# A change to a kernel

A Trainium2 kernel in raw Bass. Each change is traced through the code before it is run; then its result is given, and at the end why.

## The inputs

From the reference program:

~~~python
kernel_name = 'mk_xattn_ffn_d1_seqx_r8_2cee23'
~~~

The reference program's inputs, by name, type and shape:

~~~text
x: float32 [128, 64, 128]
ctx_1024: float32 [128, 64, 128]
mask_BxS2_bk0: bool [128, 64]
L0_xattn_Wq: float32 [128, 128]
L0_xattn_bq: float32 [128]
L0_xattn_Wk: float32 [128, 128]
L0_xattn_bk: float32 [128]
L0_xattn_Wv: float32 [128, 128]
L0_xattn_bv: float32 [128]
L0_xattn_Wo: float32 [128, 128]
L0_xattn_bo: float32 [128]
L0_ffn_wg1: float32 [128, 32]
L0_ffn_bg1: float32 [32]
L0_ffn_wg2: float32 [32, 8]
L0_ffn_w_in: float32 [8, 128, 256]
L0_ffn_w_out: float32 [8, 256, 128]
~~~

## The kernel

This version passes the check below. Parts that the changes do not touch are left out, as marked.

~~~python
import math
from contextlib import ExitStack
import numpy as np
import concourse.bass as bass
from concourse import mybir
F32 = mybir.dt.float32
F16 = mybir.dt.float16
U8 = mybir.dt.uint8
U32 = mybir.dt.uint32
ALU = mybir.AluOpType
ACT = mybir.ActivationFunctionType
AX = mybir.AxisListType.X
P = 128
B, L, D = 128, 64, 128
H = 16
DH = D // H
HH = H // 2
E, HID, G = 8, 256, 32
N = B * L
NT = N // P
U = 4
NS = NT // U
# ... lines 23 to 27 left out
VB = 32
J = H // 2
KTOP = 2
PAIRS = [(a, b) for a in range(E) for b in range(a + 1, E)]
NP = len(PAIRS)
# ... lines 33 to 53 stand in the diff
    half = D // 2
    periods = np.float32(1.0) / np.float32(10000.0) ** (np.arange(half, dtype=np.float32) / np.float32(half))
    angles = np.arange(L, dtype=np.float32)[:, None] * periods[None, :].astype(np.float32)
    return np.stack([np.sin(angles), np.cos(angles)], axis=-1).reshape(L, D).astype(np.float32)
def build(nc, x, ctxT, mask, wqT, bq, wkT, bk, wvT, bv, woT, bo, wg1, bg1, wg2, w_in, w_out, out):
    pe_c = nc.inline_tensor(np.ascontiguousarray(position_encodings().T), name="pe_t")
    ident_c = nc.inline_tensor(np.eye(P, dtype=np.float32), name="ident")
# ... lines 61 to 70 left out
    ones_c = nc.inline_tensor(ones_cols, name="value_ones")
    tri_c = nc.inline_tensor((np.arange(P)[:, None] < np.arange(P)[None, :]).astype(np.float16), name="before")
# ... lines 73 to 84 stand in the diff
    fields = {k: np.broadcast_to(np.asarray(v, np.float32), (P, np.shape(v)[-1])) for k, v in fields.items()}
    ends = np.cumsum([v.shape[1] for v in fields.values()])
# ... lines 87 to 93 stand in the diff
    pad_c = nc.inline_tensor(padding, name="padding_rows")
    rows_d = nc.dram_tensor("routed_rows", [ROWS, RW], F32, kind="Internal").ap()
    x_r = x.rearrange("(t p) d -> p t d", p=P)
    with ExitStack() as ctx:
        def sb(name, shape, dt=F32):
            return ctx.enter_context(nc.sbuf_tensor(name, shape, dt))
        def sem(name):
            return ctx.enter_context(nc.semaphore(name))
        bank = [ctx.enter_context(nc.psum_tensor(f"bank{i}", [P, 512], F32)) for i in range(4)]
        W0, W1, XB, YB = bank
        S2, PT2 = (ctx.enter_context(nc.psum_tensor(n, [P, 1024], F32)) for n in ("scores", "probs_t"))
        SA, SB, PTA, PTB = S2[:, 0:512], S2[:, 512:1024], PT2[:, 0:512], PT2[:, 512:1024]
# ... lines 106 to 110 left out
        bvb_s, cvec = sb("bvb_s", [P, P]), sb("cvec", [P, D])
        pe_s, ident = sb("pe_s", [P, L]), sb("ident_s", [P, P])
        causal = sb("causal_s", [P, L])
        ones_s = sb("ones_s", [P, 2 * VB])
# ... lines 115 to 123 stand in the diff
        negmask = sb("negmask", [P, 2, 2 * U, L], F16)
        spread_s = sb("spread_s", [P, P], F16)
        stat1, mv1, rstd1 = sb("stat1", [P, U, 6]), sb("mv1", [P, U, 2]), sb("rstd1", [P, U])
        xn = sb("xn", [P, U, D])
# ... lines 128 to 142 left out
        rows = sb("rows", [P, RR, U, RW])
# ... lines 144 to 160 left out
        s_scat = [sem(f"rows_scattered{i}") for i in range(RR)]
        s_w = sem("weights_in")
        s_x, s_cx, s_m = ([sem(f"{n}{i}") for i in range(RING)] for n in ("x_loaded", "ctx_loaded", "mask_loaded"))
# ... lines 164 to 171 left out
        s_kx = [sem(f"keys_spread{i}") for i in range(2)]
        KXD = 16 * 2 * HH
        s_wg2z = sem("wg2_zeroed")
        s_w2, s_w3 = sem("attention_constants_in"), sem("routing_constants_in")
# ... lines 176 to 187 stand in the diff
        xb = sb("xb", [P, RX, RW])
        xbT = sb("xbT", [P, RH, BLK])
        hb = sb("hb", [P, RH, 4, BLK])
        gtmp, gate = sb("gtmp", [P, 2, E]), sb("gate", [P, RH, 2])
# ... lines 192 to 219 stand in the diff
            @block.sync
            def _(sp):
# ... lines 222 to 228 stand in the diff
                def spread_keys(par):
                    for h in range(H):
                        rows_of_head = slice(h * DH, (h + 1) * DH)
                        sp.dma_start(kx[rows_of_head, par, h % HH, :], kT[rows_of_head, par, :]
# ... lines 233 to 264 left out
                def body(s, i, par):
                    for u in range(U):
# ... lines 267 to 270 left out
                        if u == 3 and s < NS - 2:
                            sp.wait_ge(s_kev, s + 3)
                            sp.wait_ge(s_sc, 4 * s + 4)
# ... lines 274 to 298 stand in the diff
            @block.tensor
            def _(pe):
                def t_x(s):
                    pe.wait_ge(s_xn, s + 1)
                    for u in range(U):
                        last = nc.tensor.transpose(W0[:, u * P:(u + 1) * P], xn[:, u, :], ident[:, :])
                    last.then_inc(s_xt, 1)
# ... lines 306 to 363 left out
                def project_o(t):
                    if t:
                        pe.wait_ge(s_res, t)
                    pe.wait_ge(s_norm, t + 1)
                    nc.tensor.matmul(YB[:, 0:P], onT[:, t % 2, :], wo_s[:, :], start=True, stop=True).then_inc(s_y, 1)
# ... lines 369 to 384 left out
                def transpose_rows(r):
                    pe.wait_ge(s_xn2, r + 1)
                    for u in range(U):
                        last = nc.tensor.transpose(W1[:, u * P:(u + 1) * P], rows[:, r % RR, u, 0:D], ident[:, :])
                    last.then_inc(s_rt, 1)
                def gate_hidden(r):
                    pe.wait_ge(s_rte, r + 1)
                    for u in range(U):
                        last = nc.tensor.matmul(W1[u * G:(u + 1) * G, 0:P], wg1_s[:, :], xt2[:, u * P:(u + 1) * P],
                                                start=True, stop=True)
                    last.then_inc(s_rg, 1)
                def gate_logits(r):
                    pe.wait_ge(s_rge, r + 1)
                    nc.tensor.matmul(YB[:, 256:256 + U * E], hid_s[:, :], wg2_s[:, :, :].rearrange("p u e -> p (u e)"),
                                     start=True, stop=True).then_inc(s_rl, 1)
                def rank_tokens(r):
                    pe.wait_ge(s_sel, r + 1)
                    o, n = 288, 288 + U * NP
                    nc.tensor.matmul(YB[:, o:n], tri_s[:, :], sel16[:, :, :].rearrange("p u e -> p (u e)"),
                                     start=True, stop=False, skip_group_check=True)
                    for k in range(1, U):
                        nc.tensor.matmul(YB[:, o + k * NP:n], ones16[:, :],
                                         sel16[:, 0:U - k, :].rearrange("p u e -> p (u e)"),
                                         start=False, stop=False, skip_group_check=True)
                    for u in range(U):
# ... lines 410 to 415 stand in the diff
                        before = u or runs(s, 1)
# ... lines 417 to 432 left out
                        if u == 0 and runs(s, 2):
                            if runs(s, 0, NS - 2):
                                pe.wait_ge(s_kev, s + 2)
# ... lines 436 to 441 stand in the diff
                        if before:
                            if u > 1 or runs(s, 1):
                                pe.wait_ge(s_res, t - 1)
                            if u == 2 and runs(s, 2):
                                pe.wait_ge(s_lsh, s - 1)
                            if u == 0 and runs(s, 3):
                                pe.wait_ge(s_pch, CNT * (s - 3) + 2)
                            if u == 1 and runs(s, 2):
                                gate_logits(s - 2)
                            if u == 3 and runs(s, 2):
                                rank_tokens(s - 2)
                            project_o(t - 1)
                        if u == 0 and runs(s, 2):
# ... lines 455 to 481 stand in the diff
                        skip_runtime_bounds_check_because="made on the chip, zero and one for blocks that hold no rows")
                    return values
                def transposes(b):
                    pe.wait_ge(s_xb[b % RX], 16 * (b // RX + 1))
                    if b > 1:
                        pe.wait_ge(s_bte, b - 1)
                    nc.tensor.transpose(TBK[b % 2][:, 0:BLK], xb[:, b % RX, 0:D], ident[:, :]).then_inc(s_bt, 1)
                def up(b):
# ... lines 490 to 493 left out
                    for j in range(2):
                        for c in range(2):
                            last = nc.tensor.matmul(UBK[b % 2][:, (2 * j + c) * BLK:(2 * j + c + 1) * BLK],
# ... lines 497 to 499 left out
                def down(b, experts):
# ... lines 501 to 503 left out
                    for j in range(2):
                        for c in range(2):
                            last = nc.tensor.matmul(DBK[b % 2][:, j * D:(j + 1) * D], hb[:, b % RH, 2 * j + c, :],
                                                    wo[:, bass.ds(experts[j], 1), c, :].rearrange("p e d -> p (e d)"),
# ... lines 508 to 517 stand in the diff
                    for b in range(first, first + n):
                        if b + 1 < NB:
                            up(b + 1)
# ... lines 521 to 526 stand in the diff
                    act.wait_ge(s_k, s + 1)
                    nc.scalar.activation(kT[:, par, :], W1[:, :], ACT.Identity, bias=bk_s[:, :]).then_inc(s_kev, 1)
# ... lines 529 to 532 left out
                def v_evac(s):
# ... lines 534 to 537 left out
                    for b in range(2):
                        for p in range(2):
                            o = b * VB + p * DH
                            last = nc.scalar.activation(vx[p * 64:p * 64 + 64, s % 2, :, :, o:o + DH],
# ... lines 542 to 552 left out
                    act.dma_start(dst, src).then_inc(s_w2, 16)
# ... lines 554 to 560 stand in the diff
                    act.wait_ge(s_r2, r + 1)
                    for u in range(U):
                        last = nc.scalar.activation(rows[:, r % RR, u, 0:D], rows[:, r % RR, u, X1:X1 + D], ACT.Identity,
                                                    bias=shift2[:, u:u + 1], scale=rstd2[:, u:u + 1])
                    last = nc.scalar.activation(rows[:, r % RR, :, TOK], token_rows[:, r * U:(r + 1) * U], ACT.Copy)
                    last.then_inc(s_xn2, 1)
# ... lines 567 to 578 left out
                def xt2_evac(r):
                    act.wait_ge(s_rt, r + 1)
                    nc.scalar.activation(xt2[:, :], W1[:, :], ACT.Copy).then_inc(s_rte, 1)
                def gate_gelu(r):
                    act.wait_ge(s_rg, r + 1)
                    if runs(r, 1):
                        act.wait_ge(s_rl, r)
                    nc.scalar.activation(hid_s[:, :], W1[:, 0:P], ACT.Gelu, bias=bg1_s[:, :]).then_inc(s_rge, 1)
                def gate_exp(r):
                    act.wait_ge(s_lsh, r + 1)
                    nc.scalar.activation(ex[:, :, :], lg[:, :, :], ACT.Exp).then_inc(s_rex, 1)
                def body(s, i, par):
                    for u in range(U):
# ... lines 592 to 613 left out
                        if u == 3 and runs(s, 1):
                            ln2_norm(s - 1)
                for s in range(NS):
# ... lines 617 to 629 stand in the diff
                        act.wait_ge(s_dn, b - RH + 1)
# ... lines 631 to 637 stand in the diff
                        skip_runtime_bounds_check_because="made on the chip, zero and one for blocks that hold no rows")
                    return values
                def copy_w_in(b, experts):
                    if b >= RH:
                        act.wait_ge(s_up, b - RH + 1)
                    for j in range(2):
                        nc.scalar.copy(wi[:, b % RH, j, :],
# ... lines 645 to 656 stand in the diff
            @block.vector
            def _(dve):
# ... lines 659 to 665 stand in the diff
                        last = nc.vector.bn_aggr(mv1[:, u, :], stat1[:, u, :])
                    last.then_inc(s_stat, 1)
# ... lines 668 to 686 left out
                def normalise(t):
                    if t > 1:
                        dve.wait_ge(s_y, t - 1)
                    dve.wait_ge(s_pv, t + 1)
                    nc.vector.reciprocal(rden[:, :], XB[:, P:2 * P]).then_inc(s_rden, 1)
                    dve.wait_ge(s_rden, t + 1)
                    nc.vector.tensor_tensor(onT[:, t % 2, :], XB[:, 0:P], rden[:, :], ALU.mult).then_inc(s_norm, 1)
                def residual(t):
                    dve.wait_ge(s_y, t + 1)
                    dve.wait_ge(s_xres, t // U + 1)
# ... lines 697 to 703 stand in the diff
                    for u in range(U):
                        last = nc.vector.bn_stats(stat2[:, u, :], rows[:, r % RR, u, X1:X1 + D])
                    last.then_inc(s_st2, 1)
                def ln2_variance():
                    for u in range(U):
                        last = nc.vector.bn_aggr(mv2[:, u, :], stat2[:, u, :])
                    last.then_inc(s_mv2, 1)
# ... lines 711 to 721 left out
                    def link(n, ins):
                        ins.then_inc(s_ch, 1)
                        dve.wait_ge(s_ch, r * CH + n)
# ... lines 725 to 752 left out
                def count_tokens(r):
                    dve.wait_ge(s_rank, r + 1)
                    run = run_s[:, :]
                    nc.vector.tensor_tensor(rank[:, :, :], YB[:, 288:288 + U * NP].rearrange("p (u e) -> p u e", e=NP),
                                            run.unsqueeze(1).broadcast_to([P, U, NP]), ALU.add
                                            ).then_inc(s_pch, 1)
                    dve.wait_ge(s_pch, CNT * r + 1)
                    nc.vector.tensor_tensor(run, YB[:, 288 + U * NP:288 + (U + 1) * NP], run, ALU.add
                                            ).then_inc(s_pch, 1)
                def positions(r):
                    dve.wait_ge(s_pch, CNT * r + 2)
                    nc.vector.tensor_tensor(rank[:, :, :], rank[:, :, :], sel16[:, :, :], ALU.mult).then_inc(s_pch, 1)
                    dve.wait_ge(s_pch, CNT * r + 3)
# ... lines 766 to 816 stand in the diff
                nc.vector.memset(two_largest[:, :, :], -2.0).then_inc(s_two, 1)
                nc.vector.memset(cum[:, :, :], 0.0).then_inc(s_cum, 1)
# ... lines 819 to 822 left out
                nc.vector.tensor_scalar(bq_scaled[:, :], bq_s[:, :], SCALE, None, ALU.mult).then_inc(s_bqs, 1)
# ... lines 824 to 838 left out
                def body(s, i, par):
                    for u in range(U):
# ... lines 841 to 849 left out
                        if u == 0 and runs(s, 3):
                            dve.wait_ge(s_y, t - 1)
                            count_tokens(s - 3)
                        if u == 2 and runs(s, 2):
                            dve.wait_ge(s_y, t - 1)
# ... lines 855 to 860 stand in the diff
                            ln1_variance()
# ... lines 862 to 885 left out
                        if u == 3 and runs(s, 2):
# ... lines 887 to 914 stand in the diff
                        dve.wait_ge(s_up, b - RH + 1)
# ... lines 916 to 921 stand in the diff
                        dve.wait_ge(s_yb, b - RH + 1)
                    if b >= RY:
                        dve.wait_ge(s_ysc[b % RY], 16 * (b // RY))
                    nc.vector.tensor_tensor(gtmp[:, :, :],
                                            xb[:, b % RX, GATE:GATE + E].unsqueeze(1).broadcast_to([P, 2, E]),
                                            expert_oh[:, b, :, :], ALU.mult).then_inc(s_gm, 1)
                    nc.vector.tensor_copy(token_row[:, b % RY:b % RY + 1], xb[:, b % RX, TOK:TOK + 1]).then_inc(s_tok, 1)
                    dve.wait_ge(s_gm, b + 1)
                    nc.vector.reduce_sum(gate[:, b % RH, :], gtmp[:, :, :], AX).then_inc(s_gt, 1)
                def gated(b):
# ... lines 932 to 937 left out
                    nc.vector.scalar_tensor_tensor(out=yb[:, b % RY, :], in0=DBK[b % 2][:, D:2 * D],
                                                   scalar=gate[:, b % RH, 1:2], in1=part[:, b % 2, :],
                                                   op0=ALU.mult, op1=ALU.add).then_inc(s_yb, 1)
                xbT_evac(0)
                xbT_evac(1)
                for b in range(NB):
                    pick_gates(b)
# ... lines 945 to 950 stand in the diff
                    pool.wait_ge(s_cx[s % RING], 16 * (s // RING + 1))
                    if s:
                        pool.wait_ge(s_k, s)
                    nc.gpsimd.tensor_tensor(ctx_k[:, :].rearrange("p (b k) -> p b k", k=L),
                                            ctx_in[:, s % RING, :].rearrange("p (b k) -> p b k", k=L), pe_s[:, :].unsqueeze(1).broadcast_to([P, 2 * U, L]),
                                            ALU.add).then_inc(s_cp, 1)
                def rstd_1(s):
# ... lines 958 to 960 left out
                    nc.gpsimd.tensor_tensor(var1[:, :], mv1[:, :, 1], eps_s[:, :], ALU.add).then_inc(s_va1, 1)
                    nc.gpsimd.tensor_tensor(shift1[:, :], mv1[:, :, 0], minus_one[:, :], ALU.mult).then_inc(s_va1, 1)
                    pool.wait_ge(s_va1, 3 * s + 2)
                    nc.gpsimd.tensor_tensor(rstd1[:, :], var1[:, :], minus_half[:, :], ALU.pow).then_inc(s_va1, 1)
                    pool.wait_ge(s_va1, 3 * s + 3)
# ... lines 966 to 972 stand in the diff
                nc.gpsimd.memset(eps_s[:, :], EPS).then_inc(s_mh, 1)
# ... lines 974 to 996 left out
                def rows_complete(r):
                    pool.wait_ge(s_gate, r + 1)
                    pool.wait_ge(s_xn2, r + 1)
                    pool.wait_ge(s_pos, r + 1)
                def scatter_rows(r, tiles):
                    for u in tiles:
                        nc.gpsimd.indirect_dma_start(
                            out=rows_d, out_offset=bass.IndirectOffsetOnAxis(ap=pos[:, r % RR, u:u + 1], axis=0),
                            in_=rows[:, r % RR, u, :], in_offset=None).then_inc(s_scat[r % RR], 16)
                def body(s, i, par):
                    for u in range(U):
                        if u == 0:
                            if runs(s, 3):
                                rows_complete(s - 3)
                                scatter_rows(s - 3, (0,))
                        if u == 1:
# ... lines 1013 to 1019 stand in the diff
                                residual_bias(s + 1)
# ... lines 1021 to 1034 stand in the diff
                def scatter_out(b):
                    pool.wait_ge(s_tok, b + 1)
                    pool.wait_ge(s_yb, b + 1)
                    nc.gpsimd.indirect_dma_start(
                        out=out, out_offset=bass.IndirectOffsetOnAxis(ap=token_row[:, b % RY:b % RY + 1], axis=0),
                        in_=yb[:, b % RY, :], in_offset=None, bounds_check=N - 1, oob_is_err=False
                        ).then_inc(s_ysc[b % RY], 16)
                rows_complete(NS - 3)
# ... lines 1043 to 1052 stand in the diff
    import concourse.bacc as bacc
    from concourse.bass_utils import run_bass_kernel_spmd
# ... lines 1055 to 1071 left out
    ins = [nc.dram_tensor(n, a.shape, mybir.dt.from_np(a.dtype), kind="ExternalInput").ap() for n, a in arrays.items()]
# ... lines 1073 to 1076 left out
~~~

## The check

Each version is built for the chip and then run in the instruction-level simulator with its race detector on. The run must end, and the outputs must be finite and agree with the reference within bounds. A version can fail by a data race, a semaphore race, a deadlock, NaN or inf, wrong values, a read of memory that it has not written, or a refusal by the build. The simulator fills memory that was never written with NaN and refuses most reads of bytes that still belong to an earlier tile.

## Change 1, to the kernel above

~~~diff
--- before.py
+++ after.py
@@ -33,21 +33,28 @@
 BLK = P
 REG = N + BLK
 NB = (N + NP * (BLK - 1)) // BLK
-assert NB <= P
+EARLY = 13
+NA = 24
+assert NB <= P and NA * BLK <= EARLY * U * P - NP * (BLK - 1)
+PART_OF = (0, NA)
+NBS = (NA, NB - NA)
 IDLE_AT = NP * REG
 ROWS = IDLE_AT + BLK
 X1, GATE, TOK = D, 2 * D, 2 * D + E
 RW = 2 * D + E + 1
-ROUND = float(1 << 23)
+ROUND = float(3 << 22)
 CH = 9
 CNT = 4
 RING = 5
 RR = 4
+RR_X = 6
 GB = 4
-GROUPS = [(b, min(GB, NB - b)) for b in range(0, NB, GB)]
-RX = 8
+GROUPS = [(p, b, min(GB, PART_OF[p] + NBS[p] - b)) for p in range(2) for b in range(PART_OF[p], PART_OF[p] + NBS[p], GB)]
+PADS_BEFORE = (4, 5)
+RX = 10
 RH = 3
-RY = 6
+RY = 10
+SCATTER_AT = (4, 12)
 SHIFTS = (1, 2, 4, 8, 16)
 LEAD = SHIFTS[-1]
 def position_encodings():
@@ -73,12 +80,12 @@
     first_of, second_of = (np.array([q[i] for q in PAIRS], np.float32) for i in range(2))
     tile_no, row_no = np.arange(NT)[None, :], np.arange(P)[:, None]
     fields = {
-        "region": np.arange(NP) * REG,
         "experts": np.arange(E),
         "bits": 2 ** np.arange(E),
         "codes": 2 ** first_of + 2 ** second_of,
         "to_next": np.concatenate([np.diff(first_of, append=0.0), np.diff(second_of, append=1.0)]),
         "base": np.stack([BLK * np.arange(P), np.zeros(P), np.ones(P)], axis=1),
+        "first": np.arange(NP + 1) * REG,
         "row": row_no,
         "token": tile_no * P + row_no,
     }
@@ -87,7 +94,7 @@
     place = {k: slice(int(e) - v.shape[1], int(e)) for (k, v), e in zip(fields.items(), ends)}
     NR = int(ends[-1])
     routing_c = nc.inline_tensor(np.ascontiguousarray(np.concatenate(list(fields.values()), axis=1)), name="routing")
-    region_c = nc.inline_tensor(np.ascontiguousarray(fields["region"]), name="region_starts")
+    region_c = nc.inline_tensor(np.ascontiguousarray(fields["first"][:, 0:NP]), name="region_starts")
     next_c = nc.inline_tensor(np.ascontiguousarray(fields["to_next"]), name="expert_steps")
     padding = np.zeros((BLK, RW), np.float32)
     padding[:, TOK] = N + np.arange(BLK)
@@ -115,9 +122,9 @@
         wg1_s, bg1_s, wg2_s = sb("wg1_s", [D, G]), sb("bg1_s", [P, 1]), sb("wg2_s", [P, U, E])
         tri_s, ones16 = sb("tri_s", [P, P], F16), sb("ones16", [P, P], F16)
         run_s, routing = sb("run_s", [P, NP]), sb("routing_s", [P, NR])
-        region_s, experts_s, bits, codes, base, row_no, token_rows = (
-            routing[:, place[k]] for k in ("region", "experts", "bits", "codes", "base", "row", "token"))
-        x_all = sb("x_all", [P, NT, D])
+        experts_s, bits, codes, base, row_no, token_rows, first_row = (
+            routing[:, place[k]] for k in ("experts", "bits", "codes", "base", "row", "token", "first"))
+        x_in = sb("x_in", [P, RR_X, U, D])
         ctx_in = sb("ctx_in", [P, RING, U * P])
         mask_in = sb("mask_in", [P, RING, 2 * U, L], U8)
         ctx_k = sb("ctx_k", [P, U * P])
@@ -176,12 +183,13 @@
         NW, NW2, NW3 = 6, 7, 5 + 2 * U
         count, blocks_f = sb("count", [P, NP]), sb("blocks_f", [P, 2, NP])
         cum = sb("cum", [P, 2, LEAD + NP])
+        apart, taken, used = sb("apart", [P, NP]), sb("taken", [P, NP + 1]), sb("used", [P, NP])
         tails = sb("tails", [P, NP], U32)
         past = sb("past", [P, NP])
         to_next, moved = sb("to_next", [P, 3, NP]), sb("moved", [P, 3, NP])
         of_block = sb("of_block", [P, 3])
         spread_out = sb("spread_out", [P, 3, P])
-        row_table, expert_table = sb("row_table", [P, P], U32), sb("expert_table", [P, P, 2], U32)
+        row_table, expert_table = sb("row_table", [P, NB], U32), sb("expert_table", [P, NB, 2], U32)
         expert_oh = sb("expert_oh", [P, NB, 2, E])
         wi_all, wo = sb("wi_all", [P, E, HID]), sb("wo", [P, E, 2, D])
         wi = sb("wi", [P, RH, 2, HID])
@@ -192,28 +200,17 @@
         part = sb("part", [P, 2, D])
         yb = sb("yb", [P, RY, D])
         token_row = sb("token_row", [P, RY], U32)
-        s_tab, s_spread, s_tabp, s_tabd, s_wo, s_cum, s_tails, s_pad = (sem(n) for n in (
-            "table_chain", "table_spread", "table_in_psum", "tables_ready", "expert_weights_in", "cum_zeroed",
+        s_tab, s_of, s_used, s_spread, s_tabp, s_tabd, s_wo, s_cum, s_tails, s_pad = (sem(n) for n in (
+            "table_chain", "bins_found", "first_part_taken", "table_spread", "table_in_psum", "tables_ready", "expert_weights_in", "cum_zeroed",
             "tails_ready", "padding_stored"))
         s_xb = [sem(f"rows_loaded{i}") for i in range(RX)]
         s_wi = sem("w_in_copied")
         s_ysc = [sem(f"out_rows_scattered{i}") for i in range(RY)]
         s_tok, s_part = (sem(n) for n in ("token_rows_ready", "first_expert_added"))
-        PAD_SP, PAD_ACT = range(0, NP // 2), range(NP // 2, NP)
-        def pad_regions(engine, queue, bins):
-            for first in range(bins.start, bins.stop, NP // 4):
-                _, values = nc.values_load_multi_w_load_instructions(
-                    tails[0:1, first:first + NP // 4], engines=[engine], min_val=0, max_val=ROWS - BLK,
-                    skip_runtime_bounds_check_because="made on the chip by counting into existing regions")
-                for k in range(NP // 4):
-                    start = (first + k) * REG
-                    at = nc.s_assert_within(values[k], start, start + N,
-                                            skip_runtime_bounds_check_because="a region holds all tokens")
-                    queue.dma_start(rows_d[bass.ds(at, BLK), :], pad_c.ap()).then_inc(s_pad, 16)
         (s_bt, s_bte, s_up, s_gl, s_dn, s_gm, s_gt, s_yb) = (sem(n) for n in (
             "block_transposed", "xbT_ready", "up_in_psum", "gelu_ready", "down_in_psum", "gate_masked", "gate_picked",
             "yb_ready"))
-        TBK, UBK, DBK = [SA, SB], [PTA, PTB], [XB, W0]
+        TBK, UBK, DBK, TABLE = [SA, SB], [PTA, PTB], [XB, W0], [W0, W1]
         def runs(s, lo=0, hi=NS - 1):
             return not isinstance(s, int) or lo <= s <= hi
         with nc.Block() as block:
@@ -222,7 +219,9 @@
                 def load_ctx(s):
                     sp.dma_start(ctx_in[:, s % RING, :], ctxT[:, s * (U * P):(s + 1) * (U * P)]).then_inc(s_cx[s % RING], 16)
                 def load_x(s):
-                    sp.dma_start(x_all[:, s * U:(s + 1) * U, :], x_r[:, s * U:(s + 1) * U, :]).then_inc(s_x[s % RING], 16)
+                    if s >= RR_X:
+                        sp.wait_ge(s_res, U * (s - RR_X + 1))
+                    sp.dma_start(x_in[:, s % RR_X, :, :], x_r[:, s * U:(s + 1) * U, :]).then_inc(s_x[s % RING], 16)
                 def load_mask(s):
                     sp.dma_start(mask_in[:, s % RING, :, :], mask[s * 2 * U:(s + 1) * 2 * U, :].partition_broadcast(P)
                                  ).then_inc(s_m[s % RING], 16)
@@ -274,25 +273,41 @@
                             spread_keys(par)
                 for s in range(NS):
                     body(s, s // 2, s % 2)
+                def pad_regions(bins):
+                    for first in range(bins.start, bins.stop, NP // 4):
+                        _, values = nc.values_load_multi_w_load_instructions(
+                            tails[0:1, first:first + NP // 4], engines=[mybir.EngineType.SP], min_val=0, max_val=ROWS - BLK,
+                            skip_runtime_bounds_check_because="made on the chip by counting into existing regions")
+                        for k in range(NP // 4):
+                            start = (first + k) * REG
+                            at = nc.s_assert_within(values[k], start, start + N,
+                                                    skip_runtime_bounds_check_because="a region holds all tokens")
+                            sp.dma_start(rows_d[bass.ds(at, BLK), :].rearrange("(a r) w -> a (r w)", a=16),
+                                         pad_c.ap().rearrange("(a r) w -> a (r w)", a=16)).then_inc(s_pad, 16)
                 def load_group(g):
-                    first, n = GROUPS[g]
+                    p, first, n = GROUPS[g]
+                    if first == PART_OF[p]:
+                        sp.wait_ge(s_tabd, 3 * p + 1)
                     _, values = nc.values_load_multi_w_load_instructions(
                         row_table[0:1, first:first + n], engines=[mybir.EngineType.SP], min_val=0, max_val=ROWS - BLK,
                         skip_runtime_bounds_check_because="made on the chip from block numbers of existing regions")
-                    if g == 0:
-                        sp.wait_ge(s_pad, 16 * (NP + 1))
+                    if first == PART_OF[p]:
+                        if p:
+                            sp.wait_ge(s_pad, 16 * (NP + 1))
                         for i in range(RR):
-                            sp.wait_ge(s_scat[i], 16 * U * (NS // RR))
+                            sp.wait_ge(s_scat[i], 16 * U * len(range(i, NS if p else EARLY, RR)))
                     for k in range(n):
                         b = first + k
                         if b >= RX:
                             sp.wait_ge(s_bt, b - RX + 1)
                             sp.wait_ge(s_yb, b - RX + 1)
                         sp.dma_start(xb[:, b % RX, :], rows_d[bass.ds(values[k], BLK), :]).then_inc(s_xb[b % RX], 16)
-                sp.wait_ge(s_tails, 1)
-                pad_regions(mybir.EngineType.SP, sp, PAD_SP)
-                sp.wait_ge(s_tabd, 1)
                 for g in range(len(GROUPS)):
+                    if g in PADS_BEFORE:
+                        if g == PADS_BEFORE[0]:
+                            sp.wait_ge(s_tails, 1)
+                        half = PADS_BEFORE.index(g)
+                        pad_regions(range(half * NP // 2, (half + 1) * NP // 2))
                     load_group(g)
                 for i in range(RY):
                     sp.wait_ge(s_ysc[i], 16 * len(range(i, NB, RY)))
@@ -410,6 +425,11 @@
                         last = nc.tensor.matmul(YB[:, n:n + NP], ones16[:, :], sel16[:, u, :],
                                                 start=False, stop=(u == U - 1), skip_group_check=True)
                     last.then_inc(s_rank, 1)
+                def turn_table(p):
+                    pe.wait_ge(s_spread, p + 1)
+                    for k in range(3):
+                        last = nc.tensor.transpose(TABLE[p][:, k * P:(k + 1) * P], spread_out[:, k, :], ident[:, :])
+                    last.then_inc(s_tabp, 1)
                 def body(s, i, par):
                     for u in range(U):
                         t = s * U + u
@@ -436,6 +456,8 @@
                             transpose_rows(s - 2)
                         if u == 3 and runs(s, 0, NS - 2):
                             project_v(s + 1)
+                        if u == 2 and s == NS - 1:
+                            turn_table(0)
                         if u == 0:
                             pe.wait_ge(s_vev, s + 1)
                         values(t, u)
@@ -455,27 +477,33 @@
                             gate_hidden(s - 2)
                 for s in range(NS):
                     body(s, s // 2, s % 2)
+                pe.wait_ge(s_pch, CNT * (NS - 3) + 2)
+                project_o(NT - 1)
                 transpose_rows(NS - 2)
                 gate_hidden(NS - 2)
-                pe.wait_ge(s_pch, CNT * (NS - 3) + 2)
-                project_o(NT - 1)
-                pe.wait_ge(s_res, NT)
-                gate_logits(NS - 2)
-                pe.wait_ge(s_rge, NS - 1)
-                transpose_rows(NS - 1)
-                pe.wait_ge(s_lsh, NS - 1)
-                rank_tokens(NS - 2)
-                gate_hidden(NS - 1)
-                pe.wait_ge(s_pch, CNT * (NS - 2) + 2)
-                gate_logits(NS - 1)
-                pe.wait_ge(s_lsh, NS)
-                rank_tokens(NS - 1)
-                pe.wait_ge(s_spread, 1)
-                for k in range(3):
-                    last = nc.tensor.transpose(W1[:, k * P:(k + 1) * P], spread_out[:, k, :], ident[:, :])
-                last.then_inc(s_tabp, 1)
+                def last_gates(b):
+                    if b == 0:
+                        pe.wait_ge(s_res, NT)
+                        gate_logits(NS - 2)
+                    if b == 3:
+                        pe.wait_ge(s_rge, NS - 1)
+                        transpose_rows(NS - 1)
+                        pe.wait_ge(s_lsh, NS - 1)
+                        rank_tokens(NS - 2)
+                    if b == 5:
+                        gate_hidden(NS - 1)
+                    if b == 7:
+                        pe.wait_ge(s_pch, CNT * (NS - 2) + 2)
+                        gate_logits(NS - 1)
+                    if b == 10:
+                        pe.wait_ge(s_lsh, NS)
+                        rank_tokens(NS - 1)
+                    if b == 13:
+                        turn_table(1)
                 def experts_of(g):
-                    first, n = GROUPS[g]
+                    p, first, n = GROUPS[g]
+                    if first == PART_OF[p]:
+                        pe.wait_ge(s_tabd, 3 * p + 2)
                     _, values = nc.values_load_multi_w_load_instructions(
                         expert_table[0:1, first:first + n, :].rearrange("p b c -> p (b c)"),
                         engines=[mybir.EngineType.PE], min_val=0, max_val=E - 1,
@@ -508,10 +536,11 @@
                                                     start=(c == 0), stop=(c == 1))
                     last.then_inc(s_dn, 1)
                 pe.wait_ge(s_wo, 32)
-                pe.wait_ge(s_tabd, 2)
-                for g, (first, n) in enumerate(GROUPS):
+                pe.wait_ge(s_tabd, 3)
+                for g, (p, first, n) in enumerate(GROUPS):
                     experts = experts_of(g)
                     if g == 0:
+                        pe.wait_ge(s_sub, NT)
                         transposes(0)
                         up(0)
                         transposes(1)
@@ -521,6 +550,7 @@
                         if b + 2 < NB:
                             transposes(b + 2)
                         down(b, experts[2 * (b - first):2 * (b - first) + 2])
+                        last_gates(b)
             @block.scalar
             def _(act):
                 def k_evac(s, par):
@@ -554,7 +584,7 @@
                 def ln1_norm(s):
                     act.wait_ge(s_r1, s + 1)
                     for u in range(U):
-                        last = nc.scalar.activation(xn[:, u, :], x_all[:, s * U + u, :], ACT.Identity,
+                        last = nc.scalar.activation(xn[:, u, :], x_in[:, s % RR_X, u, :], ACT.Identity,
                                                     bias=shift1[:, u:u + 1], scale=rstd1[:, u:u + 1])
                     last.then_inc(s_xn, 1)
                 def ln2_norm(r):
@@ -617,13 +647,16 @@
                     body(s, s // 2, s % 2)
                 xt2_evac(NS - 2)
                 gate_gelu(NS - 2)
-                gate_exp(NS - 2)
-                ln2_norm(NS - 1)
-                xt2_evac(NS - 1)
-                gate_gelu(NS - 1)
-                gate_exp(NS - 1)
-                act.wait_ge(s_tails, 1)
-                pad_regions(mybir.EngineType.Activation, act, PAD_ACT)
+                def last_gates(b):
+                    if b == 0:
+                        gate_exp(NS - 2)
+                        ln2_norm(NS - 1)
+                    if b == 3:
+                        xt2_evac(NS - 1)
+                    if b == 5:
+                        gate_gelu(NS - 1)
+                    if b == 7:
+                        gate_exp(NS - 1)
                 def gelus(b):
                     act.wait_ge(s_up, b + 1)
                     if b >= RH:
@@ -631,7 +664,9 @@
                     nc.scalar.activation(hb[:, b % RH, :, :].rearrange("p c q -> p (c q)"), UBK[b % 2][:, :],
                                          ACT.Gelu).then_inc(s_gl, 1)
                 def experts_of(g):
-                    first, n = GROUPS[g]
+                    p, first, n = GROUPS[g]
+                    if first == PART_OF[p]:
+                        act.wait_ge(s_tabd, 3 * p + 2)
                     _, values = nc.values_load_multi_w_load_instructions(
                         expert_table[0:1, first:first + n, :].rearrange("p b c -> p (b c)"),
                         engines=[mybir.EngineType.Activation], min_val=0, max_val=E - 1,
@@ -645,12 +680,12 @@
                                        wi_all[:, bass.ds(experts[j], 1), :].rearrange("p e h -> p (e h)")
                                        ).then_inc(s_wi, 1)
                 act.wait_ge(s_wo, 32)
-                act.wait_ge(s_tabd, 2)
-                for g, (first, n) in enumerate(GROUPS):
+                for g, (p, first, n) in enumerate(GROUPS):
                     experts = experts_of(g)
                     for b in range(first, first + n):
                         if b > 1:
                             gelus(b - 2)
+                            last_gates(b - 2)
                         copy_w_in(b, experts[2 * (b - first):2 * (b - first) + 2])
                 gelus(NB - 2)
                 gelus(NB - 1)
@@ -659,7 +694,7 @@
                 def ln1_stats(s):
                     dve.wait_ge(s_x[s % RING], 16 * (s // RING + 1))
                     for u in range(U):
-                        last = nc.vector.bn_stats(stat1[:, u, :], x_all[:, s * U + u, :])
+                        last = nc.vector.bn_stats(stat1[:, u, :], x_in[:, s % RR_X, u, :])
                     last.then_inc(s_st1, 1)
                 def ln1_variance():
                     for u in range(U):
@@ -697,7 +732,7 @@
                     s, u = t // U, t % U
                     if u == 0 and runs(s, RR):
                         dve.wait_ge(s_scat[s % RR], 16 * U * (s // RR))
-                    nc.vector.tensor_tensor(rows[:, s % RR, u, X1:X1 + D], YB[:, 0:P], x_all[:, t, :], ALU.add
+                    nc.vector.tensor_tensor(rows[:, s % RR, u, X1:X1 + D], YB[:, 0:P], x_in[:, s % RR_X, u, :], ALU.add
                                             ).then_inc(s_res, 1)
                 def ln2_stats(r):
                     dve.wait_ge(s_res, 4 * r + 4)
@@ -766,51 +801,64 @@
                     nc.vector.reduce_sum(pos_f[:, :], rank[:, :, :], AX).then_inc(s_pch, 1)
                     dve.wait_ge(s_pch, CNT * r + 4)
                     nc.vector.tensor_copy(pos[:, r % RR, :], pos_f[:, :]).then_inc(s_pos, 1)
-                def make_tables():
-                    links = 0
-                    def link(ins):
-                        nonlocal links
-                        ins.then_inc(s_tab, 1)
-                        links += 1
-                    nc.vector.tensor_tensor(count[:, :], run_s[:, :], region_s, ALU.subtract).then_inc(s_tab, 1)
-                    dve.wait_ge(s_tab, 1)
-                    nc.vector.tensor_scalar(blocks_f[:, 0, :], count[:, :], 1.0 / BLK, (BLK - 1) / (2.0 * BLK),
+                LINKS = 13
+                def blocks_of_bins(p):
+                    done = LINKS * p
+                    nc.vector.tensor_tensor(count[:, :], run_s[:, :], first_row[:, 0:NP], ALU.subtract).then_inc(s_tab, 1)
+                    nc.vector.tensor_tensor(apart[:, :], first_row[:, 1:NP + 1], first_row[:, 0:NP], ALU.subtract
+                                            ).then_inc(s_tab, 1)
+                    dve.wait_ge(s_tab, done + 1)
+                    nc.vector.tensor_scalar(blocks_f[:, 0, :], count[:, :], 1.0 / BLK, (BLK - 1) / (2.0 * BLK) * (1 if p else -1),
                                             ALU.mult, ALU.add).then_inc(s_tab, 1)
-                    dve.wait_ge(s_tab, 2)
+                    dve.wait_ge(s_tab, done + 3)
                     nc.vector.tensor_scalar(blocks_f[:, 1, :], blocks_f[:, 0, :], ROUND, None, ALU.add).then_inc(s_tab, 1)
-                    dve.wait_ge(s_tab, 3)
-                    dve.wait_ge(s_cum, 1)
+                    dve.wait_ge(s_tab, done + 4)
                     nc.vector.tensor_scalar(cum[:, 0, LEAD:LEAD + NP], blocks_f[:, 1, :], ROUND, None, ALU.subtract
                                             ).then_inc(s_tab, 1)
-                    dve.wait_ge(s_tab, 4)
-                    nc.vector.tensor_scalar(to_next[:, 0, :], cum[:, 0, LEAD:LEAD + NP], -float(BLK), float(REG),
-                                            ALU.mult, ALU.add).then_inc(s_tab, 1)
+                    dve.wait_ge(s_tab, done + 5)
+                    nc.vector.scalar_tensor_tensor(out=to_next[:, 0, :], in0=cum[:, 0, LEAD:LEAD + NP], scalar=-float(BLK),
+                                                   in1=apart[:, :], op0=ALU.mult, op1=ALU.add).then_inc(s_tab, 1)
+                def ends_of_bins(p):
+                    done = LINKS * p
                     for i, k in enumerate(SHIFTS):
-                        dve.wait_ge(s_tab, 5 + i)
+                        dve.wait_ge(s_tab, done + 6 + i)
                         now, then = cum[:, i % 2, :], cum[:, 1 - i % 2, :]
                         nc.vector.tensor_tensor(then[:, LEAD:LEAD + NP], now[:, LEAD:LEAD + NP],
                                                 now[:, LEAD - k:LEAD - k + NP], ALU.add).then_inc(s_tab, 1)
-                    dve.wait_ge(s_tab, 10)
-                    nc.vector.tensor_tensor(past[:, :], cum[:, len(SHIFTS) % 2, LEAD:LEAD + NP],
-                                            row_no.broadcast_to([P, NP]), ALU.is_le).then_inc(s_tab, 1)
-                    dve.wait_ge(s_tab, 11)
+                    dve.wait_ge(s_tab, done + 11)
+                def bins_of_blocks(p):
+                    done = LINKS * p
+                    nc.vector.tensor_tensor(past[:, :], ends, row_no.broadcast_to([P, NP]), ALU.is_le).then_inc(s_tab, 1)
+                    dve.wait_ge(s_tab, done + 12)
                     nc.vector.tensor_tensor(moved[:, :, :], to_next[:, :, :],
                                             past[:, :].unsqueeze(1).broadcast_to([P, 3, NP]), ALU.mult).then_inc(s_tab, 1)
-                    dve.wait_ge(s_tab, 12)
-                    nc.vector.reduce_sum(of_block[:, :], moved[:, :, :], AX).then_inc(s_tab, 1)
-                    dve.wait_ge(s_tab, 13)
+                    dve.wait_ge(s_tab, done + 13)
+                    nc.vector.reduce_sum(of_block[:, :], moved[:, :, :], AX).then_inc(s_of, 1)
+                    dve.wait_ge(s_of, p + 1)
                     nc.vector.tensor_tensor(spread_out[:, :, :], of_block[:, :].unsqueeze(2).broadcast_to([P, 3, P]),
                                             base.unsqueeze(2).broadcast_to([P, 3, P]), ALU.add
                                             ).then_inc(s_spread, 1)
-                    dve.wait_ge(s_tabp, 1)
-                    nc.vector.tensor_scalar(row_table[:, :], W1[:, 0:P], float(IDLE_AT), None, ALU.min).then_inc(s_tabd, 1)
-                    nc.vector.tensor_copy(expert_table[:, :, :], W1[:, P:3 * P].rearrange("p (c b) -> p b c", c=2)
-                                          ).then_inc(s_tabd, 1)
-                    nc.vector.tensor_tensor(expert_oh[:, :, :, :],
-                                            W1[:, P:3 * P].rearrange("p (c b) -> p b c", c=2)[:, 0:NB, :].unsqueeze(3
-                                                                     ).broadcast_to([P, NB, 2, E]),
-                                            experts_s.unsqueeze(1).unsqueeze(1).broadcast_to([P, NB, 2, E]), ALU.is_equal
+                def write_tables(p):
+                    n, mine = NBS[p], slice(PART_OF[p], PART_OF[p] + NBS[p])
+                    experts = TABLE[p][:, P:3 * P].rearrange("p (c b) -> p b c", c=2)[:, 0:n, :]
+                    dve.wait_ge(s_tabp, p + 1)
+                    nc.vector.tensor_scalar(row_table[:, mine], TABLE[p][:, 0:n], first_row[:, 0:1], float(IDLE_AT),
+                                            ALU.add, ALU.min).then_inc(s_tabd, 1)
+                    nc.vector.tensor_copy(expert_table[:, mine, :], experts).then_inc(s_tabd, 1)
+                    nc.vector.tensor_tensor(expert_oh[:, mine, :, :], experts.unsqueeze(3).broadcast_to([P, n, 2, E]),
+                                            experts_s.unsqueeze(1).unsqueeze(1).broadcast_to([P, n, 2, E]), ALU.is_equal
                                             ).then_inc(s_tabd, 1)
+                def start_second_part():
+                    nc.vector.tensor_scalar(taken[:, :], cum[:, len(SHIFTS) % 2, LEAD - 1:LEAD + NP], float(NA), None, ALU.min
+                                            ).then_inc(s_used, 1)
+                    dve.wait_ge(s_used, 1)
+                    nc.vector.tensor_tensor(used[:, :], taken[:, 1:NP + 1], taken[:, 0:NP], ALU.subtract).then_inc(s_used, 1)
+                    dve.wait_ge(s_used, 2)
+                    dve.wait_ge(s_tabd, 1)
+                    nc.vector.scalar_tensor_tensor(out=first_row[:, 0:NP], in0=used[:, :], scalar=float(BLK),
+                                                   in1=first_row[:, 0:NP], op0=ALU.mult, op1=ALU.add).then_inc(s_used, 1)
+                    dve.wait_ge(s_used, 3)
+                ends = cum[:, len(SHIFTS) % 2, LEAD:LEAD + NP]
                 nc.vector.memset(kx[:, 0, :, :], 0.0).then_inc(s_kz, 1)
                 nc.vector.memset(wg2_s[:, :, :], 0.0).then_inc(s_wg2z, 1)
                 nc.vector.memset(ones16[:, :], 1.0).then_inc(s_zero, 1)
@@ -855,6 +903,15 @@
                             take_logits(s - 2)
                         if u == 0 and runs(s, 3):
                             positions(s - 3)
+                            if s == EARLY + 2:
+                                dve.wait_ge(s_cum, 1)
+                                blocks_of_bins(0)
+                        if u == 1 and s == EARLY + 2:
+                            ends_of_bins(0)
+                            bins_of_blocks(0)
+                        if u == 3 and s == EARLY + 2:
+                            write_tables(0)
+                            start_second_part()
                         if u == 1 and ahead:
                             dve.wait_ge(s_st1, s + 3)
                             dve.wait_ge(s_r1, s + 2)
@@ -887,28 +944,41 @@
                             select(s - 2)
                 for s in range(NS):
                     body(s, s // 2, s % 2)
+                normalise(NT - 1)
                 residual(NT - 2)
                 count_tokens(NS - 3)
                 positions(NS - 3)
-                normalise(NT - 1)
                 residual(NT - 1)
                 ln2_stats(NS - 1)
                 dve.wait_ge(s_st2, NS)
                 dve.wait_ge(s_r2, NS - 1)
                 ln2_variance()
-                for r in (NS - 2, NS - 1):
+                def choose(r):
                     take_logits(r)
                     gate_probs(r)
                     find_two_largest(r)
                     dve.wait_ge(s_ch, r * CH + 9)
                     select(r)
-                    count_tokens(r)
-                    if r == NS - 1:
-                        dve.wait_ge(s_pch, CNT * r + 2)
+                def last_gates(b):
+                    if b == 0:
+                        choose(NS - 2)
+                    if b == 3:
+                        count_tokens(NS - 2)
+                        positions(NS - 2)
+                    if b == 7:
+                        choose(NS - 1)
+                    if b == 10:
+                        count_tokens(NS - 1)
+                        dve.wait_ge(s_pch, CNT * (NS - 1) + 2)
                         nc.vector.tensor_copy(tails[:, :], run_s[:, :]).then_inc(s_tails, 1)
-                    positions(r)
-                make_tables()
-                dve.wait_ge(s_tabd, 3)
+                        positions(NS - 1)
+                    if b == 11:
+                        blocks_of_bins(1)
+                        ends_of_bins(1)
+                    if b == 12:
+                        bins_of_blocks(1)
+                    if b == 14:
+                        write_tables(1)
                 def xbT_evac(b):
                     dve.wait_ge(s_bt, b + 1)
                     if b >= RH:
@@ -916,6 +986,8 @@
                     nc.vector.tensor_copy(xbT[:, b % RH, :], TBK[b % 2][:, 0:BLK]).then_inc(s_bte, 1)
                 def pick_gates(b):
                     dve.wait_ge(s_xb[b % RX], 16 * (b // RX + 1))
+                    if b in PART_OF:
+                        dve.wait_ge(s_tabd, 3 * PART_OF.index(b) + 3)
                     if b:
                         dve.wait_ge(s_gt, b)
                     if b >= RH:
@@ -945,6 +1017,7 @@
                     if b + 2 < NB:
                         xbT_evac(b + 2)
                     gated(b)
+                    last_gates(b)
             @block.gpsimd
             def _(pool):
                 def add_positions(s):
@@ -966,7 +1039,7 @@
                     nc.gpsimd.tensor_tensor(shift1[:, :], shift1[:, :], rstd1[:, :], ALU.mult).then_inc(s_r1, 1)
                 def residual_bias(s):
                     pool.wait_ge(s_xn, s + 1)
-                    v = x_all[:, s * U:(s + 1) * U, :]
+                    v = x_in[:, s % RR_X, :, :]
                     nc.gpsimd.tensor_tensor(v, v, cvec[:, :].unsqueeze(1).broadcast_to([P, U, D]), ALU.add
                                             ).then_inc(s_xres, 1)
                 nc.gpsimd.memset(minus_half[:, :], -0.5).then_inc(s_mh, 1)
@@ -1013,7 +1086,7 @@
                             if runs(s, 0, NS - 3):
                                 rstd_1(s + 2)
                             if runs(s, 3):
-                                scatter_rows(s - 3, (1,))
+                                scatter_rows(s - 3, (1,) if s < NS - 1 else (1, 2))
                         if u == 2:
                             if runs(s, 0, NS - 2):
                                 pool.wait_ge(s_norm, s * U + 1)
@@ -1021,14 +1094,14 @@
                             if runs(s, 1):
                                 rstd_2(s - 1)
                             if runs(s, 3):
-                                scatter_rows(s - 3, (2,))
+                                scatter_rows(s - 3, (2,) if s < NS - 1 else (3,))
                         if u == 3 and runs(s, 0, NS - 4):
                             if runs(s, 2):
                                 pool.wait_ge(s_ch, (s - 2) * CH + 4)
                             else:
                                 pool.wait_ge(s_norm, s * U + 2)
                             add_positions(s + 3)
-                        if u == 3 and runs(s, 3):
+                        if u == 3 and runs(s, 3, NS - 2):
                             scatter_rows(s - 3, (3,))
                 for s in range(NS):
                     body(s, s // 2, s % 2)
@@ -1043,10 +1116,11 @@
                 scatter_rows(NS - 3, (0, 1))
                 rstd_2(NS - 1)
                 scatter_rows(NS - 3, (2, 3))
-                for r in (NS - 2, NS - 1):
-                    rows_complete(r)
-                    scatter_rows(r, range(U))
                 for b in range(NB):
+                    if b in SCATTER_AT:
+                        r = NS - 2 + SCATTER_AT.index(b)
+                        rows_complete(r)
+                        scatter_rows(r, range(U))
                     scatter_out(b)
 def kernel(x, ctx_1024, mask_BxS2_bk0, L0_xattn_Wq, L0_xattn_bq, L0_xattn_Wk, L0_xattn_bk, L0_xattn_Wv, L0_xattn_bv,
            L0_xattn_Wo, L0_xattn_bo, L0_ffn_wg1, L0_ffn_bg1, L0_ffn_wg2, L0_ffn_w_in, L0_ffn_w_out):
~~~

### Trace

1. Hunks in order.
- Constants: EARLY=13, NA=24, ROUND=3<<22, RR_X=6, RX=10, RY=10, GROUPS with a part number, PADS_BEFORE, SCATTER_AT.
- Routing fields: `region` becomes `first` with NP+1 columns; `region_c` is its first NP columns.
- `x_all` becomes a ring `x_in` of 6 super-tiles.
- New `apart`, `taken`, `used`; tables NB wide; semaphores `s_of`, `s_used`; TABLE=[W0, W1].
- SP: `load_x` waits on `s_res`; all pads move to SP, before groups 4 and 5; loads in two parts.
- PE: `turn_table(p)`; the tail gates move into the expert loop as `last_gates(b)`; `s_sub` wait.
- ACT: tail gates into the loop.
- DVE: `make_tables` split in pieces with p; `normalise(NT - 1)` moved up; gates in the loop.
- Pool: scatters for s=15 regrouped; the last two scatters at b=4 and b=12.

2. Numbers: N=8192, NT=64, NS=16, NP=28, REG=8320, IDLE_AT=232960, NB=(8192+3556)//128=91. The assert: 24*128=3072 against 13*512-28*127=6656-3556=3100. It holds. NBS=(24, 67); groups 0 to 5 cover blocks 0..23, group 6 starts at 24.

3. Can part 0 read an unfilled row? At s=15 DVE runs `count_tokens(12)`, so `run_s` holds 13 super-tiles. The bias -(127/256) with rounding gives floor: n-0.496 rounds to n, n+127/128-0.496 rounds to n. The old ROUND of 2^23 would land below 2^23 for a negative value, where the spacing is a half; 1.5*2^23 keeps spacing 1 on both sides. The floors total at least 3100/128, so all 24 blocks are full and none is idle.

4. Row formula. `to_next[0]` = apart - 128*blocks, so block b of bin k gets first[0]+128*b+(first[k]-first[0])-128*(blocks before k), which is right. `taken` starts at column LEAD-1, zeroed by the memset, giving NP+1 values clipped at 24; `used` is their difference, and `first_row` moves by 128*used. Column NP stays IDLE_AT, so in part 1 an idle block gives IDLE_AT+128*(b-total), cut to IDLE_AT. `write_tables(0)` needs the old `first_row[:, 0:1]`: `dve.wait_ge(s_tabd, 1)` stands before the update. Part 1 takes the ceiling of what is left; 24 plus these stays within 91.

5. Count of `s_tab`: count 1, apart 2, blocks 3 and 4, cum 5, to_next 6, shifts 7..11, past 12, moved 13. Waits are done+1, +3, +4, +5, +6+i, +11, +12, +13, and LINKS=13. Wait 1 with apart in flight: the Trainium skill's tensor engine page calls VectorE a strict FIFO, so the first increment is the count's. `apart` is covered by wait 3. The reduce uses `s_of` p+1, spread `s_spread` p+1, tables 3 each: SP waits 1 and 4, PE and ACT 2 and 5, `pick_gates` 3 and 6. All agree.

6. Are loads of `rows_d` ordered after scatters? Part 0 waits 256, 192, 192, 192 on `s_scat`. Could super-tile 13 help `s_scat[1]` to 192 while 9 is unfinished? Before its rows are written, `residual` waits `s_scat[1]` at 64*3=192, and the scatter follows those rows, so no. Scatters of 13..15 in flight write positions above the early run of each bin; part 0 reads only full early blocks. Pads begin at the final tail and touch neither. Part 1 waits 256 on each and `s_pad` 16*29 (28 tails and the earlier idle one). The addresses are disjoint in fact.

7. Pool at s=15 scatters (0), (1,2), (3), with u=3 limited to NS-2. Four in all.

8. x ring: `load_x(6)` waits `s_res` 4, `load_x(15)` waits 40, the last residual of super-tile 9, which used slot 3. `residual` itself waits `s_xres`, which follows `s_xn`, so every reader of the slot is past. Where `load_x` is called is left out; a deadlock there cannot be shown from the printed lines.

9. PSUM. `turn_table(0)` writes W0 at s=15, u=2, after DVE's u=1 work; no projection for s=16 exists. The exact last reader of W0 is in left-out lines. `down(1)` writes W0 only after `pe.wait_ge(s_tabd, 3)`, when DVE has read the table. `turn_table(1)` writes W1 at b=13; the last W1 reader, `gate_gelu(15)`, is behind `s_rge` 16, waited in `gate_logits(15)` at b=7. SA and SB: `pe.wait_ge(s_sub, NT)` replaces the ordering the old table wait gave. XB: `project_o(63)` waits `s_norm` 64 before `down(0)`.

10. YB: `gate_logits(14)` waits `s_res` 64; `rank_tokens(14)` at b=3 waits `s_lsh` 15; `gate_logits(15)` waits `s_pch` 58; `rank_tokens(15)` waits `s_lsh` 16. DVE reads and PE writes of the bank alternate.

11. Deadlock by hand at the tail. DVE's `normalise(63)` needs `s_y` 62 and `s_pv` 64; `values(63)` is issued before `project_o(62)`, which needs only `s_res` 62, so no circle. b=0: ACT issues `gelus(0)`, then `gate_exp(14)` needing DVE's choose after `gated(0)`; PE issues `down(0)` and then the logits. DVE waits on that exp, ACT on those logits, PE on neither before it issues the logits. b=3: rows 15 were normalised by ACT after `gelus(0)`; `rstd_2(15)` on Pool precedes its scatter loop. b=5 `gate_hidden(15)` needs `xt2_evac(15)`, on ACT after `gelus(3)`. b=7, 10, 13 chain similarly, each need satisfied by the same or a smaller block.

12. SP stops before group 4 until `s_tails`, set by DVE at b=10. DVE there needs up to `xbT_evac(12)`; blocks 0..15 are loaded, block 15 needing `s_yb` 6. It opens. Blocks 24 and on need `s_tabd` 4 at DVE b=14, which needs `transposes(16)`; SP has that in group 4. Scatter of 14 at Pool b=4 needs positions from DVE b=3; that of 15 at b=12 needs DVE b=10, and with RY=10 DVE goes to b=21 without `scatter_out(12)`. No circle.

13. Shared buffers in the moved gates: `xt2` is rewritten after `s_rg` 15, `hid_s` after `s_rl` 15, `sel16` after `s_rank` 15, `spread_out` part 1 after `s_tabp` 1. The table columns of part 1 (24..90) do not meet those read for part 0.

14. Legality and space: the new ops have one PSUM input at most, fp32 pointer scalars, integer outputs in SBUF. `x_in` saves 20 KiB; the wider `xb` and `yb` add about 4 KiB.

15. No fault found. The riskiest access is the part-0 load of `rows_d` beside running scatters and pads; the `s_scat` wait over `range(i, NS if p else EARLY, RR)` and the NA assert close it. The doubt left is in hidden lines: where `load_x` is called and who last reads W0. The forecast is a pass.

Verdict before the run: it passes the check (chance of passing: 73 in 100).

### Result

The version passed the check. It also gave the right result on a Trainium2 chip.

## Why change 1 passed

A near version produced NaN or inf:

~~~text
NonfiniteError: routed_rows has 33920 nan elements, 100%
~~~

From that version to this one:

~~~diff
--- before.py
+++ after.py
@@ -43,5 +43,5 @@
 X1, GATE, TOK = D, 2 * D, 2 * D + E
 RW = 2 * D + E + 1
-ROUND = float(1 << 23)
+ROUND = float(3 << 22)
 CH = 9
 CNT = 4
~~~

The likeliest break was the rounding of block counts. In part 0 the bias is `(BLK - 1) / (2.0 * BLK) * (1 if p else -1)`, which is -127/256, so a bin with few tokens gives a negative `blocks_f`.

With `float(1 << 23)` the fp32 sum falls just below 2^23, where the spacing is 0.5. By arithmetic, a bin holding 0 to 31 tokens then rounds to -0.5 blocks. That half enters `cum` and `to_next`, so row starts move by 64 rows or a wrong set of bins counts as past.

With `float(3 << 22)`, 1.5 * 2^23, the sum stays where the spacing is 1, and the result is the integer floor. The floors total at least 25, so the 24 early blocks are full.

The near version differs in this line alone. Its message counts 33920 elements, 128 * 265: one `BLK` by `RW` load holding nothing but NaN, so rows never written. Which block it was is not named; likely a part-0 load at a false row. The kernel before the change used 2^23 safely because its bias was always positive.

The rule comes from fp32 spacing and the code; the Trainium skill gives only that VectorE computes in fp32.

The trace in hindsight. Step 3 decided it: it named the spacing of a half below 2^23 and the spacing of 1 at 1.5 * 2^23, which the near version confirms.

Step 11 is false where it says `project_o(62)` "needs only `s_res` 62": it also waits `s_norm` 63, raised by `normalise(62)`, earlier on DVE, so no circle follows.

Steps 8 and 9 rested partly on left-out lines, the calls of `load_x` and the last reader of W0. The pass settles both for the simulator, and the chip gave the right result.

To carry over. When a bias that rounds by adding and subtracting a large fp32 constant changes sign, check that the sum cannot drop below a power of two, where the spacing halves.
